# A change to a kernel

A Trainium2 kernel in raw Bass. Each change is traced through the code before it is run; then its result is given, and at the end why.

## The inputs

From the reference program:

~~~python
kernel_name = 'mk_adaln_d4_jaxref_r8_15a42c'
~~~

The reference program's inputs, by name, type and shape:

~~~text
L0_attn_x: float32 [16, 256, 256]
L0_attn_log_decay: float32 [16]
L0_attn_Wq: float32 [256, 256]
L0_attn_Wk: float32 [256, 256]
L0_attn_Wv: float32 [256, 256]
L0_attn_Wo: float32 [256, 256]
L0_attn_Wg1: float32 [256, 16]
L0_attn_Wg2: float32 [16, 256]
L0_attn_norm_w: float32 [256]
L0_ffn_lut: float32 [16]
L0_ffn_gate_idx: int32 [688, 256]
L0_ffn_up_idx: int32 [688, 256]
L0_ffn_down_idx: int32 [256, 688]
L0_c: float32 [16, 256]
L0_wmod: float32 [256, 1536]
L1_attn_Wq: float32 [256, 256]
L1_attn_Wk: float32 [256, 256]
L1_attn_Wv: float32 [256, 256]
L1_attn_Wo: float32 [256, 256]
L1_attn_lq1: float32 [8]
L1_attn_lk1: float32 [8]
L1_attn_lq2: float32 [8]
L1_attn_lk2: float32 [8]
L1_ffn_gate_w: float32 [8, 256]
L1_ffn_expert_w: float32 [8, 256, 256]
L1_ffn_expert_b: float32 [8, 256]
L1_c: float32 [16, 256]
L1_wmod: float32 [256, 1536]
L2_attn_B: float32 [128, 256]
L2_attn_C: float32 [256, 128]
L2_attn_D: float32 [256]
L2_ffn_weight: float32 [256, 256]
L2_ffn_lora_A: float32 [8, 16, 256]
L2_ffn_lora_B: float32 [8, 256, 16]
L2_ffn_router_w: float32 [8, 256]
L2_c: float32 [16, 256]
L2_wmod: float32 [256, 1536]
L3_attn_w_qkv: float32 [256, 768]
L3_attn_w_out: float32 [256, 256]
L3_attn_decay_param: float32 [16]
L3_ffn_select_weight: float32 [8, 256, 8]
L3_ffn_select_mean_diff: float32 [8, 256]
L3_ffn_imp_center: float32 [8]
L3_ffn_imp_slope: float32 [8]
L3_ffn_lora_update: float32 [8, 256, 8]
L3_ffn_lora_degen: float32 [8, 256, 8]
L3_ffn_bias_w: float32 [8, 256]
L3_ffn_debias_w: float32 [8, 256]
L3_c: float32 [16, 256]
L3_wmod: float32 [256, 1536]
~~~

## The kernel

This version passes the check below. Parts that the changes do not touch are left out, as marked.

~~~python
import math
from contextlib import ExitStack
import numpy as np
import concourse.bass as bass
from concourse import mybir
F32 = mybir.dt.float32
BF16 = mybir.dt.bfloat16
I32 = mybir.dt.int32
ALU = mybir.AluOpType
ACT = mybir.ActivationFunctionType
AX = mybir.AxisListType
P = 128
B = 16
T = 256
TT = T // P
D = 256
KH = D // P
LAYERS = 4
SECTIONS = 6
LN_EPS = 1e-5
HEADS = 16
HD = D // HEADS
INTER = 688
FT = -(-INTER // P)
LUT = 16
# ... lines 26 to 33 left out
class Idx:
    def __init__(self, reg, off):
        self.reg, self.off = reg, off
    def __add__(self, k):
        return Idx(self.reg, self.off + k)
    def __sub__(self, k):
        return Idx(self.reg, self.off - k)
    @property
    def n(self):
        return self.off if self.reg is None else self.reg + self.off
    @property
    def par(self):
        return self.off % 2
    @property
    def ok(self):
        return self.reg is not None or 0 <= self.off < B
class Sig:
    def __init__(self, sem, base, per):
        self.sem, self.base, self.per = sem, base, per
    def __call__(self, b, k=None):
        k = self.per if k is None else k
        if b.reg is None:
            v = self.base + self.per * b.off + k
            assert v > 0
            return self.sem, v
        return self.sem, b.reg * self.per + (self.base + self.per * b.off + k)
class Signals:
    def __init__(self, sig):
# ... lines 62 to 67 left out
        self.bias_ps, self.clip, self.den_ps, self.e, self.ed = \
            sig("bias_ps"), sig("clip"), sig("den_ps"), sig("e"), sig("ed")
# ... lines 70 to 83 left out
        self.parts, self.pick, self.picked, self.prob, self.pv = \
            sig("parts"), sig("pick"), sig("picked"), sig("prob"), sig("pv")
# ... lines 86 to 97 left out
def slots(eng, slot, first, steady, last):
    lo, hi = steady
    assert lo % 2 == 0 and hi % 2 == 0 and hi > lo
    for i in range(first, lo):
# ... lines 102 to 107 left out
def layout(**inputs):
# ... lines 109 to 113 left out
    out["c"] = np.ascontiguousarray(np.stack([two(a[f"L{i}_c"].T) for i in range(LAYERS)], 1))
    out["wmod"] = np.stack([a[f"L{i}_wmod"] for i in range(LAYERS)])
    ident = np.eye(P, dtype=f)
    out["ident"] = ident
# ... lines 118 to 136 left out
    out["l0_idx"] = np.concatenate([two(a["L0_ffn_gate_idx"].T).reshape(P, -1), two(a["L0_ffn_up_idx"].T).reshape(P, -1),
                                    down.reshape(P, -1)], 1)
    out["l0_lut"] = a["L0_ffn_lut"]
    out["iota"] = np.arange(16, dtype=f)
# ... lines 141 to 151 left out
    out["ident_b"] = ident.astype(bf)
# ... lines 153 to 175 left out
def build(nc, ins, y_out, first=0, last=8):
    ctx = ExitStack()
    with ctx:
        def sem(name):
            return ctx.enter_context(nc.semaphore(name))
        taken = {}
        def sb(name, shape, dt=F32, stack=ctx):
            taken[stack] = taken.get(stack, 0) + math.prod(shape[1:]) * (2 if dt == BF16 else 4)
            return stack.enter_context(nc.sbuf_tensor(name, shape, dt))
        common = ["stat_raw", "stat", "rstd_raw", "rstd", "xn", "xT", "h", "hfree", "y", "x"]
        per_phase = {
            "L0_attn": {"q_ps": 1, "k_ps": 1, "v_ps": 1, "q": 1, "k": 1, "v": 1, "kg": 1, "qdec": 1, "kdec": 1,
                        "gate_ps": 1, "state_ps": 1, "gate": 1, "state": 1, "score": 8, "prob": 8, "pv": 8, "oT": 1,
                        "otok_ps": 2, "u": 2, "sq": 1, "ms": 1, "rn_raw": 1, "rn": 1, "og": 1, "ogT_ps": 1, "ogT": 1,
                        "y_ps": 1, "pick": 1, "picked": 1},
# ... lines 191 to 199 left out
            "L3_attn": {"q_ps": 1, "k_ps": 1, "q": 1, "k": 1, "eq": 1, "ek": 1, "v": 1, "scan": 1, "sumk": 1,
                        "num": 1, "qs": 1, "den_ps": 1, "clip": 1, "rden": 1, "o": 1, "y_ps": 1},
# ... lines 202 to 210 left out
        for p in range(first, last):
# ... lines 212 to 215 left out
        def ga_loaded(pl, b):
            v = 16 * (B // 2) * pl + 16 * (b.off // 2 + 1)
            return ga_in[b.par], v if b.reg is None else b.reg * 8 + v
        x_in = [sem("x_in_first"), sem("x_in_rest")]
        const_in = sem("const_in")
        idx_in = sem("idx_in")
        wmod_in = [sem("wmod_in0"), sem("wmod_in1")]
        ga_scr = sem("ga_scratch")
        w_in = [sem(f"w_in_{p}") for p in range(8)]
        out_done = sem("out_done")
        mod_sems = {n: sem("mod_" + n) for n in ("silu", "rows_ps", "rows", "col_ps", "col", "sign", "clip", "both", "ga")}
        X = sb("X", [P, B, TT, D])
        ident = sb("ident", [P, P])
        cT = sb("cT", [P, LAYERS, KH, B])
        scT = sb("scT", [P, LAYERS, KH, B])
        modT = sb("modT", [P, 2 * LAYERS, 2, KH, B])
# ... lines 232 to 238 left out
        zero = sb("zero", [P, 1])
# ... lines 240 to 250 left out
        y_sb = [sb(f"y_sb{i}", [P, TT, D]) for i in range(2)]
        ga_dram = nc.dram_tensor("ga_dram", (2 * LAYERS, B, D), F32, kind="Internal").ap()
        PS = ctx.enter_context(nc.psum_tensor("PS", [P, 8, 512], F32))
        half_set = sem("half_set")
        kmask_in = [sem("kmask_in0"), sem("kmask_in1")]
        setup = {n: sem("set_" + n) for n in ("exp", "wo", "zero", "decay", "pads", "dexp", "dsum", "ddec",
# ... lines 257 to 259 left out
        work = ExitStack()
# ... lines 261 to 265 left out
        work = ExitStack()
# ... lines 267 to 272 left out
        work = ExitStack()
# ... lines 274 to 284 left out
        l3_mx, l3_ht, l3_oms = wbuf("l3_mx", [NS + E, T]), wbuf("l3_ht", [P, TT, D]), wbuf("l3_oms", [P, TT])
        l3_n, l3_z, l3_zz = sb("l3_n", [E, T], F32, work), sb("l3_z", [E, T], F32, work), sb("l3_zz", [NS + E, T], F32, work)
        l3_ez, l3_ee, l3_y1 = sb("l3_ez", [P, TT, E], F32, work), sb("l3_ee", [P, TT, E], F32, work), sb("l3_y1", [P, TT, D], F32, work)
        work.close()
        lut_w = sb("lut_w", [P, 2 * KH * INTER + FT * D])
        l2_dd_set = sem("l2_dd_set")
        ffn_size = max(taken[w] for w in taken if w is not ctx)
# ... lines 292 to 299 stand in the diff
        l2_b = sb("l2_b", [P, KH, P], F32, work)
        l2_c = sb("l2_c", [P, D], F32, work)
        l2_d = sb("l2_d", [P, KH], F32, work)
        l2_dd = sb("l2_dd", [P, KH, P], F32, work)
        l2_st = [sb(f"l2_st{i}", [P, T], F32, work) for i in range(2)]
        work.close()
        work = ExitStack()
        l0_pick = sb("l0_pick", [P, 2 * KH * INTER + FT * D], F32, work)
        l0_idx = sb("l0_idx", [P, 2 * KH * INTER + FT * D], I32, work)
        kmask = wbuf("l0_kmask", [P, 8, KH, T])
# ... lines 310 to 325 left out
        l0_lut = sb("l0_lut", [P, LUT], F32, work)
        iota = sb("iota", [P, LUT], F32, work)
        qT, kT = wbuf("l0_qT", [P, KH, T]), wbuf("l0_kT", [P, KH, T], 1)
        vpad = wbuf("l0_vpad", [P, TT, HEADS, 32])
# ... lines 330 to 337 left out
        work = ExitStack()
# ... lines 339 to 359 left out
        before = taken[work] - 4 * (3 * T + 2 * FT * T) + 9 * 1024
        work = ExitStack()
        sb("before", [P, before // 4], F32, work)
# ... lines 363 to 365 left out
        work = ExitStack()
# ... lines 367 to 381 left out
        def xb(b):
            return X[:, bass.ds(b.n, 1), :, :].rearrange("p a t d -> p (a t) d")
        def has(pl, b):
            return pl > 0 or b.ok
        def ln_stats(dve, pl, s, b):
            if pl == 0:
                if b.reg is None and b.off < 4:
                    dve.wait_ge(x_in[0], 16)
                else:
                    dve.wait_ge(x_in[1], 16)
# ... lines 392 to 401 left out
        def ln_rstd(pool, pl, s, b):
# ... lines 403 to 405 left out
            pool.tensor_tensor(rs[b.par][:, :], mv[b.par][:, :, 1], eps[:, 0:TT], ALU.add).then_inc(s.rstd_raw.sem, 1)
# ... lines 407 to 416 left out
        def ln_transpose(pe, pl, s, b):
# ... lines 418 to 420 left out
            for kh in range(KH):
                for t in range(TT):
                    last_ = pe.transpose(PS[:, 0, kh * T + t * P:kh * T + (t + 1) * P],
                                         xn[b.par][:, t, kh * P:(kh + 1) * P], ident[:, :])
            last_.then_inc(s.xT.sem, 1)
        def modulate(act, pl, s, b):
            sub = first + pl
# ... lines 428 to 430 left out
            for kh in range(KH):
                last_ = act.activation(hT[b.par][:, kh, :], PS[:, 0, kh * T:(kh + 1) * T], ACT.Identity,
                                       bias=modT[:, sub, 0, kh, bass.ds(b.n, 1)],
                                       scale=modT[:, sub, 1, kh, bass.ds(b.n, 1)])
            last_.then_inc(s.h.sem, 1)
        def gate_load(sp, pl, s, b):
            if has(pl, b - 2):
                sp.wait_ge(*s.y(b - 2))
            sp.dma_start(ga_sb[b.par][:, :], ga_dram[first + pl, bass.ds(b.n, 1), :].rearrange("a d -> (a d)")
                         .partition_broadcast(P)).then_inc(ga_in[b.par], 16)
        def gated(dve, pl, s, b, out_ps):
# ... lines 442 to 444 left out
            dve.tensor_tensor(y_sb[b.par][:, :, :], out_ps, ga_sb[b.par][:, :].unsqueeze(1).broadcast_to([P, TT, D]),
                              ALU.mult).then_inc(s.y.sem, 1)
        def add_to_x(pool, pl, s, b):
            pool.wait_ge(*s.y(b))
            pool.tensor_tensor(xb(b), xb(b), y_sb[b.par][:, :, :], ALU.add).then_inc(s.x.sem, 1)
        def psum_free(pe, pl):
            if pl > 0:
                pe.wait_ge(*sigs[pl - 1].y(Idx(None, B - 1)))
            elif first > 0:
                mod_done(pe)
        def memory_free(eng, pl):
            if pl > 0:
                if first + pl == 1:
                    eng.wait_ge(*sigs[pl - 1].x(Idx(None, B - 1)))
            elif first > 0:
                mod_done(eng)
        def mod_done(eng):
            eng.wait_ge(ga_scr, 16 * LAYERS)
            eng.wait_ge(mod_sems["col"], LAYERS)
        begun = {}
        depth = lambda step, pl: (2 if step in (ln_stats, ln_rstd) else 1) + (1 if first + pl == 2 else 0)
        def ahead(step, eng, pl, i, k):
            b = i + k
            if b.reg is not None or b.off < B:
                if b.ok and (b.reg is not None or b.off >= begun.get((step, pl), 0)):
                    step(eng, pl, sigs[pl], b)
            elif i.off < B and pl + 1 < len(sigs) and b.off - B < depth(step, pl + 1):
                step(eng, pl + 1, sigs[pl + 1], Idx(None, b.off - B))
                begun[step, pl + 1] = b.off - B + 1
        M = mod_sems
        def mod_tensor(pe):
            pe.wait_ge(const_in, 16 * n_const)
            pe.wait_ge(M["silu"], 1)
            for i in range(LAYERS):
                pe.wait_ge(wmod_in[i % 2], 16 * (i // 2 + 1))
                if i:
                    pe.wait_ge(M["rows"], i)
                for n in range(3):
                    for kh in range(KH):
                        last_ = pe.matmul(PS[0:B, 1 + n, :], scT[:, i, kh, :], wmod[i % 2][:, kh, n * 512:(n + 1) * 512],
                                          start=kh == 0, stop=kh == KH - 1)
                last_.then_inc(M["rows_ps"], 1)
                pe.wait_ge(M["rows"], i + 1)
                if i:
                    pe.wait_ge(M["col"], i)
                for sub in range(2):
                    for c in range(2):
# ... lines 492 to 508 stand in the diff
                dve.wait_ge(M["col_ps"], i + 1)
                cols = PS[:, 4, 0:8 * B].rearrange("p (s c k) -> p s c k", s=2, c=2)
# ... lines 511 to 533 stand in the diff
            return PS[0:rows, i, :]
        def kmask_ready(b):
            v = 16 * 8 * (b.off // 2 + 1)
            return kmask_in[b.par], v if b.reg is None else b.reg * 64 + v
        def l0a_tensor(pe, pl, s):
            psum_free(pe, pl)
            pe.wait_ge(w_in[0], 16 * len(weights[0]))
            pe.wait_ge(setup["wo"], 1)
            pe.wait_ge(setup["pads"], 1)
            def project(b):
                h = hT[b.par]
                pe.wait_ge(*s.h(b))
                if b.reg is not None or b.off >= 1:
# ... lines 547 to 563 left out
                for kh in range(KH):
                    last_ = pe.matmul(PS[0:HD, 2, D:D + T], l0_wg1[:, kh, :], h[:, kh, :], start=kh == 0, stop=kh == 1)
                last_.then_inc(s.hfree.sem, 1)
            def gate_state(b):
# ... lines 568 to 574 left out
                for m in range(KH):
                    last_ = pe.matmul(bank(2)[:, m * D:(m + 1) * D], kdec[b.par][:, m * P:(m + 1) * P],
                                      vpad[b.par][:, 0, 8 * m:8 * m + 8, :], start=True, stop=True)
                last_.then_inc(s.state_ps.sem, 1)
            def values(b, u):
# ... lines 580 to 583 left out
                o = PS[:, 6 + g // 2, (g % 2 * 2 + t) * P:(g % 2 * 2 + t + 1) * P]
# ... lines 585 to 588 left out
                for j in range(4):
                    last_ = pe.matmul(o[32 * j:32 * j + 32], vpad[b.par][:, t, 4 * g + j, :], prob[u % 4][:, j, :],
                                      start=t == 0, stop=True)
                last_.then_inc(s.pv.sem, 1)
            def by_token(b):
                pe.wait_ge(*s.oT(b))
                for t in range(TT):
                    for g in range(4):
                        last_ = pe.transpose(bank(3 + t)[:, g * P:(g + 1) * P], oT[:, g, t, :], ident[:, :])
                    last_.then_inc(s.otok_ps.sem, 1)
            def normed_T(b):
                pe.wait_ge(*s.og(b))
                for kh in range(KH):
                    for t in range(TT):
                        last_ = pe.transpose(bank(3)[:, kh * T + t * P:kh * T + (t + 1) * P],
                                             og_sb[:, t, kh * P:(kh + 1) * P], ident[:, :])
# ... lines 605 to 639 left out
            def t_scores(b, u):
# ... lines 641 to 649 left out
                for j in range(4):
                    h = 4 * g + j
                    last_ = pe.matmul(bank(3 + u % 3)[:, j * P:(j + 1) * P], kmask[b.par][:, h % 8, h // 8, t * P:(t + 1) * P],
# ... lines 653 to 655 left out
        def l0a_scalar(act, pl, s):
# ... lines 657 to 663 left out
            def slot(i):
                b = i
                if b.ok:
# ... lines 667 to 678 left out
                    act.activation(vpad[b.par][:, :, :, 0:HD].rearrange("p t h e -> p (t h) e"),
# ... lines 680 to 686 left out
                    act.activation(g1T[b.par][:, :], PS[0:HD, 2, D:D + T], ACT.Copy).then_inc(s.kg.sem, 1)
                if (i - 1).ok:
# ... lines 689 to 691 left out
                    act.activation(oT[:, :, :, :].rearrange("p g t c -> p (g t c)"), PS[:, 6:8, :].rearrange("p a n -> p (a n)"),
                                   ACT.Copy).then_inc(s.oT.sem, 1)
                if (i - 2).ok:
                    act.wait_ge(*s.ogT_ps(i - 2))
                    if (i - 3).ok:
                        act.wait_ge(*s.y_ps(i - 3))
                    act.activation(ogT_sb[:, :, :].rearrange("p k t -> p (k t)"), bank(3), ACT.Copy).then_inc(s.ogT.sem, 1)
                if b.ok:
                    act.wait_ge(*s.gate_ps(b))
                    act.activation(gate[b.par][:, :, :].rearrange("p t d -> p (t d)"), bank(1), ACT.Tanh, scale=0.5)\
# ... lines 702 to 714 stand in the diff
            last_.then_inc(setup["wo"], 1)
            dve.wait_ge(setup["exp"], 1)
# ... lines 717 to 729 stand in the diff
                        dve.wait_ge(*s.otok_ps(b, t + 1))
                        if t == 0:
                            dve.wait_ge(*s.gate(b))
                            if (b - 1).ok:
                                dve.wait_ge(*s.sq(b - 1))
                        dve.scalar_tensor_tensor(u_sb[:, t, :].rearrange("p (h e) -> p h e", e=HD),
                                                 gate[b.par][:, t, :].rearrange("p (h e) -> p h e", e=HD), 1.0,
                                                 bank(3 + t).rearrange("p (h e) -> p h e", e=32)[:, :, 0:HD],
                                                 ALU.add, ALU.mult).then_inc(s.u.sem, 1)
# ... lines 739 to 756 left out
                if not (i - 1).ok and (i - 2).ok:
                    mean_square(i - 2)
                    norm(i - 2)
                ahead(ln_apply, dve, pl, i, 1)
                if i.ok:
                    dve.wait_ge(*s.state_ps(i))
# ... lines 763 to 768 stand in the diff
            def mean_square(b):
                dve.wait_ge(*s.sq(b))
                if (b - 1).ok:
                    dve.wait_ge(*s.rn(b - 1))
                dve.tensor_reduce(ms_sb[:, :], sq_sb[:, :, :].rearrange("p t (h e) -> p (t h) e", e=HD), AX.X, ALU.add)\
                   .then_inc(s.ms.sem, 1)
            def norm(b):
                dve.wait_ge(*s.rn(b))
                if (b - 1).ok:
                    dve.wait_ge(*s.ogT_ps(b - 1))
                dve.tensor_tensor(og_sb[:, :, :].rearrange("p t (h e) -> p (t h) e", e=HD),
                                  u_sb[:, :, :].rearrange("p t (h e) -> p (t h) e", e=HD),
                                  ms_sb[:, :].unsqueeze(2).broadcast_to([P, TT * HEADS, HD]), ALU.mult).then_inc(s.og.sem, 1)
# ... lines 782 to 788 stand in the diff
                ahead(ln_rstd, pool, pl, i, 2)
                if (i - 2).ok:
                    b = i - 2
                    pool.wait_ge(*s.u(b))
                    pool.tensor_tensor(sq_sb[:, :, :], u_sb[:, :, :], u_sb[:, :, :], ALU.mult).then_inc(s.sq.sem, 1)
                    pool.wait_ge(*s.ms(b))
                    pool.tensor_tensor(ms_sb[:, :], ms_sb[:, :], eps_sum[:, 0:TT * HEADS], ALU.add).then_inc(s.rn_raw.sem, 1)
# ... lines 796 to 805 left out
                if i.ok:
                    pool.wait_ge(*s.pick(i))
                    pool.tensor_tensor(lut_w[:, :], lut_w[:, :], l0_pick[:, :], ALU.add).then_inc(s.picked.sem, 1)
# ... lines 809 to 811 left out
        def l0a_sync(sp, pl, s, i):
            if i.ok:
                sp.wait_ge(*s.k(i))
                for r in range(8):
                    sp.dma_start(kmask[i.par][16 * r:16 * r + 16, r, :, :], kT[0][16 * r:16 * r + 16, :, :])\
                      .then_inc(kmask_in[i.par], 16)
        gate_w = lut_w[:, 0:KH * INTER].rearrange("p (k n) -> p k n", k=KH)
        up_w = lut_w[:, KH * INTER:2 * KH * INTER].rearrange("p (k n) -> p k n", k=KH)
        down_w = lut_w[:, 2 * KH * INTER:].rearrange("p (m d) -> p m d", m=FT)
        rows_of = lambda m: min(P, INTER - m * P)
        def l0f_tensor(pe, pl, s):
            psum_free(pe, pl)
            def slot(i):
                if i.ok:
                    pe.wait_ge(*s.h(i))
                    for m in range(FT):
# ... lines 828 to 832 left out
                        for n, w in enumerate((gate_w, up_w)):
                            for kh in range(KH):
                                last_ = pe.matmul(PS[0:r, 1 + m % 3, n * T:(n + 1) * T], w[:, kh, m * P:m * P + r],
# ... lines 836 to 858 left out
        def l0f_scalar(act, pl, s):
            memory_free(act, pl)
            def slot(i):
                if i.ok:
                    for m in range(FT):
# ... lines 864 to 869 left out
                        act.activation(act_sb[m % 3][0:r, :], PS[0:r, 1 + m % 3, 0:T], ACT.Silu).then_inc(s.gate.sem, 1)
# ... lines 871 to 875 left out
        def l0f_vector(dve, pl, s):
            memory_free(dve, pl)
            def slot(i):
# ... lines 879 to 881 left out
                if i.ok:
                    for m in range(FT):
# ... lines 884 to 887 left out
                        dve.tensor_tensor(hid[i.par][0:r, m, :], act_sb[m % 3][0:r, :], PS[0:r, 1 + m % 3, T:2 * T],
# ... lines 889 to 895 left out
        def l3a_tensor(pe, pl, s):
            psum_free(pe, pl)
            pe.wait_ge(w_in[6], 16 * len(weights[6]))
            def slot(i):
# ... lines 900 to 911 left out
                if (i - 1).ok:
                    b = i - 1
                    pe.wait_ge(*s.qs(b))
                    if (b - 1).ok:
                        pe.wait_ge(*s.clip(b - 1))
# ... lines 917 to 944 left out
        def l3a_vector(dve, pl, s):
            memory_free(dve, pl)
            def slot(i):
                ahead(ln_stats, dve, pl, i, 2)
                ahead(ln_apply, dve, pl, i, 1)
                if i.ok:
                    for n, done, ready in ((0, s.q, s.eq), (1, s.k, s.ek)):
# ... lines 952 to 955 left out
                        dve.scalar_tensor_tensor(l3_qk[n][:, :, :].rearrange("p k t -> p (k t)"), l3_e[n][:, :], 1.0, l3_r[n][:, :],
                                                 ALU.min, ALU.add).then_inc(done.sem, 1)
                    dve.wait_ge(*s.k(i))
                    for m in range(KH):
                        last_ = dve.tensor_tensor_scan(l3_sk[:, m, :], l3_dec[:, m:m + 1].broadcast_to([P, T]), l3_qk[1][:, m, :],
                                                       0.0, ALU.mult, ALU.add)
# ... lines 962 to 966 left out
                    for m in range(KH):
                        last_ = dve.tensor_tensor_scan(l3_skv[:, m, :], l3_dec[:, m:m + 1].broadcast_to([P, T]), l3_kv[:, m, :],
                                                       0.0, ALU.mult, ALU.add)
                    last_.then_inc(s.scan.sem, 1)
                if (i - 1).ok:
# ... lines 972 to 975 left out
                    dve.tensor_scalar(l3_den[:, :], bank(4), EPS_DEN, None, ALU.max).then_inc(s.clip.sem, 1)
                    dve.wait_ge(*s.clip(b))
# ... lines 978 to 983 left out
            dve.tensor_scalar(l3_dec[:, :], l3_dec[:, :], 1.0, None, ALU.add).then_inc(setup["dsum"], 1)
# ... lines 985 to 1012 left out
        def logit_bank(pl):
            return bank(7 if PHASES[first + pl] == "L2_ffn" else 5)
# ... lines 1015 to 1023 left out
        def first_of(dve, link, vals, top, one):
            link(dve.tensor_reduce(top, vals, AX.X, ALU.max))
            link(dve.tensor_tensor(rt_eq[:, :, :], vals, top.unsqueeze(2).broadcast_to([P, TT, E]), ALU.is_equal))
            link(dve.tensor_tensor(rt_eq[:, :, :], rt_eq[:, :, :], rank[:, :, :], ALU.mult))
            link(dve.tensor_reduce(rt_r[:, :], rt_eq[:, :, :], AX.X, ALU.max))
            link(dve.tensor_tensor(one, rank[:, :, :], rt_r[:, :].unsqueeze(2).broadcast_to([P, TT, E]), ALU.is_equal))
        def route(dve, pl, s, b):
            n = [0]
            def link(ins):
                n[0] += 1
                ins.then_inc(s.rt.sem, 1)
# ... lines 1035 to 1039 left out
            link(dve.scalar_tensor_tensor(rt_l[:, :, :], rt_o[:, 0], -BIG, rt_l[:, :, :], ALU.mult, ALU.add))
# ... lines 1041 to 1045 left out
            link(dve.tensor_scalar(rt_w[:, 0, :], rt_e[:, :], 1.0, None, ALU.add))
# ... lines 1047 to 1050 left out
            dve.tensor_tensor(rt_g[b.par][:, :, :], rt_o[:, 0], rt_o[:, 1], ALU.add).then_inc(s.g.sem, 1)
        def route_exp(act, pl, s, b):
            act.wait_ge(*s.ed(b))
            if PHASES[first + pl] == "L3_ffn":
# ... lines 1055 to 1057 left out
        def gates_T(pe, pl, s, b, bk):
# ... lines 1059 to 1061 left out
            for t in range(TT):
                last_ = pe.transpose(PS[0:E, bk, t * P:(t + 1) * P], rt_g[b.par][:, t, :], ident[:, :])
            last_.then_inc(s.gT_ps.sem, 1)
        def gates_T_copy(act, pl, s, b, bk):
            act.wait_ge(*s.gT_ps(b))
            act.activation(rt_gT[:, :], PS[0:E, bk, 0:T], ACT.Copy).then_inc(s.gT.sem, 1)
# ... lines 1068 to 1116 left out
        def l1f_vector(dve, pl, s):
            memory_free(dve, pl)
            dve.wait_ge(w_in[3], 16 * len(weights[3]))
            def slot(i):
                b = i
                ahead(ln_stats, dve, pl, i, 2)
                if b.ok:
                    n = 0
                    for q in range(4):
                        for e in range(2):
                            for t in range(TT):
# ... lines 1128 to 1138 left out
                                dve.scalar_tensor_tensor(l1_acc[b.par][:, t, :], bank(1 + (2 * q + t) % 4)[:, e * D:(e + 1) * D],
                                                         rt_g[b.par][:, t, x_:x_ + 1], l1_acc[b.par][:, t, :],
                                                         ALU.mult, ALU.add).then_inc(s.acc.sem, 1)
# ... lines 1142 to 1232 left out
        def l3f_tensor(pe, pl, s):
# ... lines 1234 to 1241 left out
            def slot(i):
# ... lines 1243 to 1262 left out
                if (i - 2).ok:
# ... lines 1264 to 1267 left out
                    pe.matmul(PS[0:NS + E, 7, 0:T], l3_e72[:, :], rt_gT[:, :], start=True, stop=True).then_inc(s.se_ps.sem, 1)
# ... lines 1269 to 1297 left out
        def l3f_scalar(act, pl, s):
            memory_free(act, pl)
            act.wait_ge(setup["f_set"], 1)
            def slot(i):
                if i.ok:
# ... lines 1303 to 1307 left out
                    act.activation(l3_sq[0:NS, :], PS[0:NS, 1, 0:T], ACT.Square, bias=l3_c1[:, 0:1]).then_inc(s.sq.sem, 1)
# ... lines 1309 to 1324 left out
        def l3f_vector(dve, pl, s):
# ... lines 1326 to 1337 left out
            dve.tensor_reduce(l3_md2[:, :], l3_mdsq[:, :], AX.X, ALU.add).then_inc(f, 1)
            dve.wait_ge(f, 2)
            dve.tensor_tensor(l3_c0[:, :], l3_c0[:, :], l3_tail[:, :], ALU.add).then_inc(setup["f_set"], 1)
            dve.wait_ge(setup["f_set"], 1)
            def slot(i):
                ahead(ln_apply, dve, pl, i, 1)
                if (i - 1).ok:
                    b = i - 1
                    dve.wait_ge(*s.hfree(b))
                    dve.tensor_scalar(l3_n[:, :], PS[0:E, 3, T:2 * T], l3_md2[:, 0:1], None, ALU.add).then_inc(s.zr.sem, 1)
# ... lines 1348 to 1350 left out
                    dve.tensor_tensor(l3_n[:, :], l3_n[:, :], PS[0:E, 3, 0:T], ALU.mult).then_inc(s.zr.sem, 1)
# ... lines 1352 to 1362 left out
                if (i - 2).ok:
# ... lines 1364 to 1367 left out
                    dve.tensor_tensor(l3_zz[:, :], PS[0:NS + E, 7, 0:T], l3_mx[b.par][:, :], ALU.mult).then_inc(s.zz.sem, 1)
                if (i - 1).ok:
                    b = i - 1
                    n = [0]
                    def link(ins):
                        n[0] += 1
                        ins.then_inc(s.tk.sem, 1)
# ... lines 1375 to 1379 left out
                    dve.tensor_scalar(l3_oms[b.par][:, :], rt_m[:, 0, :], -1.0, 1.0, ALU.mult, ALU.add).then_inc(s.oms.sem, 1)
                    dve.tensor_tensor(rt_g[b.par][:, :, :], rt_o[:, 0], rt_m[:, 0, :].unsqueeze(2).broadcast_to([P, TT, E]),
                                      ALU.mult).then_inc(s.g.sem, 1)
                if (i - 2).ok:
# ... lines 1384 to 1387 left out
                    for t in range(TT):
                        dve.scalar_tensor_tensor(l3_y1[:, t, :], l3_ht[b.par][:, t, :], l3_oms[b.par][:, t:t + 1],
                                                 bank(4)[:, t * D:(t + 1) * D], ALU.mult, ALU.add).then_inc(s.y1.sem, 1)
# ... lines 1391 to 1409 left out
        def l1a_tensor(pe, pl, s):
# ... lines 1411 to 1527 left out
            def normed_T(b):
# ... lines 1529 to 1531 left out
                for kh in range(KH):
                    for t in range(TT):
                        last_ = pe.transpose(bank(4)[:, kh * T + t * P:kh * T + (t + 1) * P],
                                             l1_og[:, t, kh * P:(kh + 1) * P], ident[:, :])
# ... lines 1536 to 1577 left out
        def l1a_scalar(act, pl, s):
# ... lines 1579 to 1581 left out
            def copy_maxT(b, half_):
# ... lines 1583 to 1585 left out
                act.activation(maxT[half_][:, :], PS[0:48, 1, :].bitcast(BF16)[:, 0:T], ACT.Copy).then_inc(s.mT.sem, 1)
# ... lines 1587 to 1636 left out
        def l1a_vector(dve, pl, s):
# ... lines 1638 to 1643 left out
            dve.tensor_reduce(lam[:, 0:2], lam_p[:, :, :], AX.X, ALU.add).then_inc(setup["a_dot"], 1)
# ... lines 1645 to 1648 left out
            def maxima(b, gg):
                for n in range(3):
# ... lines 1651 to 1656 left out
                    dve.tensor_reduce(to, src, AX.X, ALU.max, negate=True).then_inc(s.max.sem, 1)
# ... lines 1658 to 1667 left out
            def subtract(b):
                dve.wait_ge(*s.u(b))
                pair = l1_t[:, :, :, :].rearrange("p q (h two) e -> p (q h) two e", two=2)
                dve.scalar_tensor_tensor(l1_att[:, :, :], pair[:, :, 1, :], lam[:, 2:3], pair[:, :, 0, :], ALU.mult, ALU.add)\
                   .then_inc(s.att.sem, 1)
            def slot(i):
                ahead(ln_stats, dve, pl, i, 3)
                for k in range(8):
# ... lines 1676 to 1681 left out
                    if (i - 1).ok:
# ... lines 1683 to 1685 left out
                        if k == 5:
                            dve.wait_ge(*s.sq(b))
                            dve.tensor_reduce(l1_ms[:, :], l1_sq[:, :, :], AX.X, ALU.add).then_inc(s.ms.sem, 1)
# ... lines 1689 to 1708 left out
        def l1a_pool(pool, pl, s):
# ... lines 1710 to 1712 left out
            def split_qk(b):
# ... lines 1714 to 1717 left out
                pool.tensor_tensor(qk_parts[b.par][:, 1, :, :], qk_rest[:, :, :], zero[:, :].unsqueeze(1).broadcast_to([P, 2, KH * T]), ALU.add).then_inc(s.split.sem, 1)
# ... lines 1719 to 1721 left out
            def split_max(b, half_):
# ... lines 1723 to 1725 left out
                nil = zero[:, :].unsqueeze(1).unsqueeze(1).broadcast_to([P, TT, 2, 8])
# ... lines 1727 to 1731 left out
                pool.tensor_tensor(part(0), m, nil, ALU.add).then_inc(s.msplit.sem, 1)
# ... lines 1733 to 1735 left out
                pool.tensor_tensor(part(1), rest, nil, ALU.add).then_inc(s.msplit.sem, 1)
                pool.wait_ge(*s.msplit(b, 3 * half_ + 3))
                pool.tensor_tensor(part(2), rest, part(1), ALU.subtract).then_inc(s.mparts.sem, 1)
            def slot(i):
# ... lines 1740 to 1744 left out
                if (i - 1).ok:
# ... lines 1746 to 1749 left out
                    pool.tensor_tensor(l1_ms[:, :], l1_ms[:, :], eps_sum1[:, 0:TT * HEADS], ALU.add).then_inc(s.rn_raw.sem, 1)
# ... lines 1751 to 1764 left out
        def l1a_stack_sync(sp, pl, s, i):
            if i.reg is None and i.off == 0:
# ... lines 1767 to 1771 left out
            for pr in range(2):
# ... lines 1773 to 1779 left out
                sp.dma_start(QS[i.par][r0:r0 + 3, :, pr, :], ins["no_max"]).then_inc(stack_in[i.par], 16)
# ... lines 1781 to 1791 left out
        def l2a_tensor(pe, pl, s):
# ... lines 1793 to 1795 left out
            def slot(i):
                b = i
                if b.ok:
# ... lines 1799 to 1801 left out
                    for kh in range(KH):
                        last_ = pe.matmul(PS[:, 1, 0:T], l2_b[:, kh, :], hT[b.par][:, kh, :], start=kh == 0, stop=kh == 1)
                    last_.then_inc(s.state_ps.sem, 1)
                ahead(ln_transpose, pe, pl, i, 1)
                if b.ok:
# ... lines 1807 to 1809 left out
                    for t in range(TT):
                        o = PS[:, 2 + b.par, t * D:(t + 1) * D]
# ... lines 1812 to 1817 left out
        def l2a_scalar(act, pl, s):
            memory_free(act, pl)
            def slot(i):
                if i.ok:
# ... lines 1822 to 1824 left out
                    act.activation(l2_st[i.par][:, :], PS[:, 1, 0:T], ACT.Tanh).then_inc(s.state.sem, 1)
                ahead(modulate, act, pl, i, 1)
            slots(act, slot, -1, (2, 14), B - 1)
        def l2a_vector(dve, pl, s):
            memory_free(dve, pl)
            dve.wait_ge(w_in[4], 48)
            for kh in range(KH):
                last_ = dve.tensor_scalar(l2_dd[:, kh, :], ident[:, :], l2_d[:, kh:kh + 1], None, ALU.mult)
            last_.then_inc(l2_dd_set, 1)
            def slot(i):
                ahead(ln_stats, dve, pl, i, 2)
                ahead(ln_apply, dve, pl, i, 1)
                if i.ok:
                    dve.wait_ge(*s.hfree(i))
                    gated(dve, pl, s, i, PS[:, 2 + i.par, :].rearrange("p (t d) -> p t d", t=TT))
            slots(dve, slot, -2, (2, 14), B - 1)
        def plain_pool(pool, pl, s):
            memory_free(pool, pl)
            def slot(i):
# ... lines 1844 to 1846 left out
                if first + pl == 1 and i.reg is None and i.off == 0 and pl + 1 < len(sigs):
# ... lines 1848 to 1853 left out
        consts = [(ident[:, :], ins["ident"]), (rank[:, :, :], ins["rank"]), (cT[:, :, :, :], ins["c"])]
        n_const = len(consts)
        rows = lambda x: x.partition_broadcast(P)
        weights = {0: [(l0_w[n][:, :, :], ins["l0_w" + n]) for n in "qkvo"] + [
            (l0_wg1[:, :, :], ins["l0_wg1"]), (l0_wg2[:, :], ins["l0_wg2"]), (l0_ld[:, :], rows(ins["l0_ld"])),
            (l0_ld_col[:, :], ins["l0_ld_col"]), (l0_ld_row[:, :], rows(ins["l0_ld_row"])), (l0_nw[:, :], ins["l0_nw"]),
            (l0_age[:, :], ins["l0_age"]), (causal[:, :], ins["causal"]), (count[:, :], ins["count"]), (left[:, :], ins["left"]),
            (l0_own[:, :], ins["l0_own"].rearrange("p k d -> p (k d)")),
            (l0_lut[:, :], rows(ins["l0_lut"])), (iota[:, :], rows(ins["iota"]))],
            1: [],
            2: [(l1_w[n][:, :, :], ins["l1_w" + n]) for n in "qkvo"] + [
                (lam_v[:, :, :, :], rows(ins["lam_v"])), (ident_b[:, :], ins["ident_b"]), (later4[:, :, :], ins["later4"]),
                (earlier4[:, :, :], ins["earlier4"])],
            3: [(l1_we[:, :, :, :], ins["l1_we"]), (l1_gw[:, :, :], ins["l1_gw"]), (l1_eb[:, :], ins["l1_eb"])],
            5: [(l2_la[:, :, :], ins["l2_la"]), (l2_w[:, :, :], ins["l2_w"]), (l2_rw[:, :, :], ins["l2_rw"]),
                (l2_lb[:, :], ins["l2_lb"]), (l2_sel[:, :], ins["l2_sel"])],
            7: [(l3_sw[:, :, :], ins["l3_sw"]), (l3_up[:, :, :], ins["l3_up"]), (l3_md[:, :, :], ins["l3_md"]),
                (l3_db[:, :, :], ins["l3_db"]), (l3_mdr[:, :], ins["l3_mdr"]), (l3_cs[:, :], ins["l3_cs"]), (l3_dg[:, :], ins["l3_dg"]),
                (l3_blk[:, :], ins["l3_blk"]), (l3_own[:, :], ins["l3_own"]), (l3_e72[:, :], ins["l3_e72"]),
                (l3_tail[:, :], ins["l3_tail"]), (l3_one[:, :], ins["l3_one"])],
            6: [(l3_wqkv[:, :, :], ins["l3_wqkv"]), (l3_wo[:, :, :], ins["l3_wo"]), (l3_same[:, :], ins["l3_same"]),
                (l3_dec[:, :], ins["l3_dec"])],
            4: [(l2_b[:, :, :], ins["l2_b"]), (l2_c[:, :], ins["l2_c"]), (l2_d[:, :], ins["l2_d"])]}
        @block.sync
        def _(sp):
            for to, src in consts:
                sp.dma_start(to, src).then_inc(const_in, 16)
# ... lines 1881 to 1887 stand in the diff
            mod_sync(sp)
            if first:
                for to, src in weights[first]:
                    sp.dma_start(to, src).then_inc(w_in[first], 16)
            if first == 0:
                sp.dma_start(l0_idx[:, :], ins["l0_idx"]).then_inc(idx_in, 16)
            for p in range(first, last):
                pl = p - first
                if p == 0:
                    sp.wait_ge(setup["pads"], 1)
                def slot(i):
# ... lines 1899 to 1902 left out
                    if i.reg is None and i.off == 1 and pl + 1 < len(sigs):
# ... lines 1904 to 1914 left out
                    if p == last - 1 and (i - 2).ok:
                        o = i - 2
                        sp.wait_ge(*sigs[pl].x(o))
                        sp.dma_start(y_out[bass.ds(o.n, 1)].rearrange("a (t p) d -> p (a t) d", p=P), xb(o)).then_inc(out_done, 16)
                slots(sp, slot, -1 if p == 2 else 0, (4, 14), B - 1)
            for o in (Idx(None, B - 2), Idx(None, B - 1)):
                sp.wait_ge(*sigs[-1].x(o))
                sp.dma_start(y_out[bass.ds(o.n, 1)].rearrange("a (t p) d -> p (a t) d", p=P), xb(o)).then_inc(out_done, 16)
            sp.wait_ge(out_done, 16 * B)
        @block.gpsimd
        def _(pool):
            pool.memset(eps[:, :], LN_EPS)
            pool.memset(zero[:, :], 0.0)
# ... lines 1928 to 1933 stand in the diff
        @block.scalar
        def _(act):
            mod_scalar(act)
            act.wait_ge(M["col"], LAYERS)
            for p in range(first, last):
                scalar_of[p](act, p - first, sigs[p - first])
        @block.vector
        def _(dve):
            mod_vector(dve)
            for p in range(first, last):
                vector_of[p](dve, p - first, sigs[p - first])
        @block.tensor
        def _(pe):
            mod_tensor(pe)
            for p in range(first, last):
                tensor_of[p](pe, p - first, sigs[p - first])
def declare_and_build(nc, arrays, first=0, last=8):
    ins = {k[3:]: nc.dram_tensor(k, v.shape, mybir.dt.from_np(v.dtype), kind="ExternalInput").ap() for k, v in arrays.items()}
    out = nc.dram_tensor("y_out", (B, T, D), F32, kind="ExternalOutput").ap()
    build(nc, ins, out, first, last)
# ... lines 1954 to 1961 left out
~~~

## The check

Each version is built for the chip and then run in the instruction-level simulator with its race detector on. The run must end, and the outputs must be finite and agree with the reference within bounds. A version can fail by a data race, a semaphore race, a deadlock, NaN or inf, wrong values, a read of memory that it has not written, or a refusal by the build. The simulator fills memory that was never written with NaN and refuses most reads of bytes that still belong to an earlier tile.

## Change 1, to the kernel above

~~~diff
--- before.py
+++ after.py
@@ -292,8 +292,8 @@
         beyond = ffn_size - 4 * (2 * KH * INTER + FT * D)
         work = ExitStack()
         wmod = [sb(f"wmod{i}", [P, KH, SECTIONS * D], F32, work) for i in range(2)]
-        mrow = [sb(f"mrow{i}", [B, SECTIONS, D], F32, work) for i in range(2)]
-        gtmp = sb("gtmp", [B, 3, 2, D], F32, work)
+        mrow = sb("mrow", [B, SECTIONS, D], F32, work)
+        g_out = sb("g_out", [B, 2, D], F32, work)
         work.close()
         work = ExitStack()
         sb(f"beyond{len(taken)}", [P, beyond // 4], F32, work)
@@ -492,17 +492,17 @@
                         for kh in range(KH):
                             at = ((sub * 2 + c) * KH + kh) * B
                             last_ = pe.transpose(PS[:, 4, at:at + B],
-                                                 mrow[i % 2][:, 3 * sub + c, kh * P:(kh + 1) * P], ident[0:B, 0:B])
+                                                 mrow[:, 3 * sub + c, kh * P:(kh + 1) * P], ident[0:B, 0:B])
                 last_.then_inc(M["col_ps"], 1)
         def mod_scalar(act):
             act.wait_ge(const_in, 16 * n_const)
             act.activation(scT[:, :, :, :], cT[:, :, :, :], ACT.Silu).then_inc(M["silu"], 1)
             for i in range(LAYERS):
                 act.wait_ge(M["rows_ps"], i + 1)
-                if i >= 2:
-                    act.wait_ge(M["col_ps"], i - 1)
-                    act.wait_ge(M["both"], i - 1)
-                act.activation(mrow[i % 2][:, :, :].rearrange("p s d -> p (s d)"), PS[0:B, 1:4, :].rearrange("p a n -> p (a n)"),
+                if i:
+                    act.wait_ge(M["col_ps"], i)
+                    act.wait_ge(M["both"], i)
+                act.activation(mrow[:, :, :].rearrange("p s d -> p (s d)"), PS[0:B, 1:4, :].rearrange("p a n -> p (a n)"),
                                ACT.Copy).then_inc(M["rows"], 1)
         def mod_vector(dve):
             for i in range(LAYERS):
@@ -511,23 +511,26 @@
                 to = modT[:, 2 * i:2 * i + 2, :, :, :].rearrange("p s c k b -> p s c (k b)")
                 dve.tensor_copy(to[:, :, 0, :], cols[:, :, 0, :])
                 dve.tensor_scalar(to[:, :, 1, :], cols[:, :, 1, :], 1.0, None, ALU.add).then_inc(M["col"], 1)
-                g = mrow[i % 2][:, 2:SECTIONS:3, :]
+                g = mrow[:, 2:SECTIONS:3, :]
+                size, twice = y_sb[0][0:B], y_sb[1][0:B]
+                dve.scalar_tensor_tensor(size, g, -1.0, g, ALU.mult, ALU.max).then_inc(M["sign"], 1)
+                dve.tensor_scalar(twice, g, 0.0, 2.0, ALU.is_ge, ALU.mult).then_inc(M["both"], 1)
+                dve.wait_ge(M["sign"], i + 1)
+                dve.tensor_scalar(size, size, 0.25, None, ALU.max).then_inc(M["clip"], 1)
+                dve.wait_ge(M["clip"], i + 1)
+                dve.wait_ge(M["both"], i + 1)
                 if i:
                     dve.wait_ge(ga_scr, 16 * i)
-                dve.scalar_tensor_tensor(gtmp[:, 0], g, -1.0, g, ALU.mult, ALU.max).then_inc(M["sign"], 1)
-                dve.tensor_scalar(gtmp[:, 1], g, 0.0, 2.0, ALU.is_ge, ALU.mult).then_inc(M["both"], 1)
-                dve.wait_ge(M["sign"], i + 1)
-                dve.tensor_scalar(gtmp[:, 0], gtmp[:, 0], 0.25, None, ALU.max).then_inc(M["clip"], 1)
-                dve.wait_ge(M["clip"], i + 1)
-                dve.wait_ge(M["both"], i + 1)
-                dve.scalar_tensor_tensor(gtmp[:, 2], gtmp[:, 1], -1.0, gtmp[:, 0], ALU.add, ALU.mult).then_inc(M["ga"], 1)
+                dve.scalar_tensor_tensor(g_out[:, :, :], twice, -1.0, size, ALU.add, ALU.mult).then_inc(M["ga"], 1)
         def mod_sync(sp):
             for i in range(LAYERS):
                 if i >= 2:
                     sp.wait_ge(M["rows_ps"], i - 1)
                     sp.dma_start(wmod[i % 2][:, :, :], ins["wmod"][i].rearrange("(k p) n -> p k n", p=P)).then_inc(wmod_in[i % 2], 16)
+                if i == 3:
+                    sp.dma_start(X[:, 4:B], ins["x"][4:B].rearrange("b t p d -> p b t d")).then_inc(x_in[1], 16)
                 sp.wait_ge(M["ga"], i + 1)
-                sp.dma_start(ga_dram[2 * i:2 * i + 2].rearrange("s b d -> b s d"), gtmp[:, 2]).then_inc(ga_scr, 16)
+                sp.dma_start(ga_dram[2 * i:2 * i + 2].rearrange("s b d -> b s d"), g_out[:, :, :]).then_inc(ga_scr, 16)
             sp.wait_ge(ga_scr, 16 * LAYERS)
         LOOP0 = (4, 14)
         def bank(i, rows=P):
@@ -702,13 +705,14 @@
                        .then_inc(s.gate.sem, 1)
                 ahead(modulate, act, pl, i, 1)
             slots(act, slot, -1, LOOP0, B + 1)
+        def l0a_pads(pool):
+            for i in range(2):
+                pool.memset(kmask[i][:, :, :, :], 0.0)
+                last_ = pool.memset(vpad[i][:, :, :, :], 0.0)
+            last_.then_inc(setup["pads"], 1)
+            pool.memset(lut_w[:, :], 0.0).then_inc(setup["zero"], 1)
         def l0a_vector(dve, pl, s):
             memory_free(dve, pl)
-            dve.wait_ge(ga_scr, 16 * LAYERS)
-            for i in range(2):
-                dve.memset(kmask[i][:, :, :, :], 0.0)
-                last_ = dve.memset(vpad[i][:, :, :, :], 0.0)
-            last_.then_inc(setup["pads"], 1)
             dve.wait_ge(w_in[0], 16 * len(weights[0]))
             for m in range(KH):
                 last_ = dve.tensor_scalar(l0_wo_n[:, m, :], l0_w["o"][:, m, :], l0_nw[:, m:m + 1], HD ** 0.5, ALU.mult, ALU.mult)
@@ -717,13 +721,15 @@
             dve.tensor_tensor(l0_decay[:, :, :], l0_decay[:, :, :], causal[:, :].unsqueeze(1).broadcast_to([P, HEADS, P]),
                               ALU.mult).then_inc(setup["decay"], 1)
             dve.wait_ge(idx_in, 16)
+            def pick(i):
+                if (i - 1).ok:
+                    dve.wait_ge(*s.picked(i - 1))
+                dve.tensor_scalar(l0_pick[:, :], l0_idx[:, :], iota[:, bass.ds(i.n, 1)], l0_lut[:, bass.ds(i.n, 1)],
+                                  ALU.is_equal, ALU.mult).then_inc(s.pick.sem, 1)
             def slot(i):
                 ahead(ln_stats, dve, pl, i, 2)
-                if i.ok:
-                    if (i - 1).ok:
-                        dve.wait_ge(*s.picked(i - 1))
-                    dve.tensor_scalar(l0_pick[:, :], l0_idx[:, :], iota[:, bass.ds(i.n, 1)], l0_lut[:, bass.ds(i.n, 1)],
-                                      ALU.is_equal, ALU.mult).then_inc(s.pick.sem, 1)
+                if i.ok and (i.reg is not None or i.off > 0):
+                    pick(i)
                 if (i - 2).ok:
                     b = i - 2
                     for t in range(TT):
@@ -763,6 +769,8 @@
                     if (i - 2).ok:
                         dve.wait_ge(*s.pv(i - 2))
                     dve.tensor_tensor(state[i.par][:, :], bank(2), l0_own[:, :], ALU.mult).then_inc(s.state.sem, 1)
+                if i.reg is None and i.off == 0:
+                    pick(i)
                 if (i - 2).ok:
                     dve.wait_ge(*s.y_ps(i - 2))
                     gated(dve, pl, s, i - 2, bank(4).rearrange("p (t d) -> p t d", t=TT))
@@ -782,7 +790,6 @@
             slots(dve, slot, -2, LOOP0, B + 1)
         def l0a_pool(pool, pl, s):
             memory_free(pool, pl)
-            pool.memset(lut_w[:, :], 0.0).then_inc(setup["zero"], 1)
             pool.wait_ge(setup["zero"], 1)
             pool.wait_ge(setup["exp"], 1)
             def slot(i):
@@ -1881,7 +1888,6 @@
             for i in range(2):
                 sp.dma_start(wmod[i][:, :, :], ins["wmod"][i].rearrange("(k p) n -> p k n", p=P)).then_inc(wmod_in[i], 16)
             sp.dma_start(X[:, 0:4], ins["x"][0:4].rearrange("b t p d -> p b t d")).then_inc(x_in[0], 16)
-            sp.dma_start(X[:, 4:B], ins["x"][4:B].rearrange("b t p d -> p b t d")).then_inc(x_in[1], 16)
             if first == 0:
                 for to, src in weights[first]:
                     sp.dma_start(to, src).then_inc(w_in[first], 16)
@@ -1928,6 +1934,8 @@
             pool.memset(eps_sum[:, :], 4 * HD * LN_EPS)
             pool.memset(eps_sum1[:, :], HD * LN_EPS)
             pool.memset(half[:, :], -0.5).then_inc(half_set, 1)
+            if first == 0:
+                l0a_pads(pool)
             pool.wait_ge(half_set, 1)
             for p in range(first, last):
                 pool_of.get(p, plain_pool)(pool, p - first, sigs[p - first])
~~~

### Trace

1. The diff, hunk by hunk.
- Hunk 1: `mrow` becomes one buffer; `gtmp` [B,3,2,D] is replaced by `g_out` [B,2,D]; the scope shrinks.
- Hunk 2: PE transposes read the single `mrow`; the ACT copy waits `col_ps >= i`, `both >= i`.
- Hunk 3: `mod_vector` uses `y_sb[0][0:B]`, `y_sb[1][0:B]` as scratch; the `ga_scr` wait moves in front of the `g_out` write; the `X[:, 4:B]` load moves into `mod_sync` at `i == 3`.
- Hunk 4: the `kmask`, `vpad`, `lut_w` memsets move to `l0a_pads` on GpSimd; `dve.wait_ge(ga_scr, 16 * LAYERS)` leaves `l0a_vector`.
- Hunks 5, 6: `pick(0)` moves late into slot 0.
- Hunk 7: the `lut_w` memset leaves `l0a_pool`.
- Hunk 8: the early X load is removed.
- Hunk 9: `l0a_pads(pool)` runs at the start of the GpSimd program.

2. Single `mrow`. Does the ACT write of layer i overtake a reader of layer i-1? Readers: the PE transposes (`col_ps`, last transpose), the `size` op (`M["sign"]`) and the `twice` op (`M["both"]`). For i = 1, 2, 3 ACT waits `col_ps >= i` and `both >= i`. `both` sits on the later of the two DVE readers. The old code also used `both` only, and the Trainium skill, "PSUM — Partial Sum Buffer", states the VectorE queue is strict FIFO. DVE reads `mrow` after `col_ps >= i + 1`, which PE raises after `rows >= i + 1`. Cycle test: ACT i needs `both` i from DVE layer i-1, which needs `col_ps` i, which needs `rows` i from ACT i-1. The chain runs backwards only.

3. `y_sb` as scratch. Shape [16,2,256] equals `g`'s [16,2,256]; all start at partition 0. Layer i+1's write of `size` follows layer i's read in the `ga` op on the same engine, with two instructions between. In phase 0, `gated` on DVE writes `y_sb` many instructions later, over all 128 partitions, before `add_to_x` reads after `s.y(b)`. Read-after-write pairs carry `sign`, `clip`, `both` waits. Nothing fails here.

4. `g_out`. The write of layer i waits `ga_scr >= 16 * i`; at that time only i stores can have been issued, since store i needs `ga >= i + 1`. The count is unambiguous.

5. X load. At i = 3 SP waits `rows_ps >= 2`, loads `wmod[1]`, then X. `ln_stats` waits `x_in[1] >= 16` after `mod_vector` ends; no dependency of the mod phase on it. `X` lives in `ctx`, aliasing nothing.

6. Aliasing of the moved memsets. `wmod`, `mrow`, `g_out` are allocated in a `work` scope opened after `lut_w`, then closed. The scope holding `l0_pick`, `l0_idx`, `kmask` opens afterwards at the same base; the printed lines show no `beyond` padding in it. Per partition: `wmod` is 2 × 2 × 1536 × 4 = 24576 bytes, `mrow` 6144, `g_out` 2048, total 32768. Before the change: 24576 + 12288 + 6144 = 43008. `l0_pick` holds 2·2·688 + 6·256 = 4288 floats = 17152 bytes; `l0_idx` the same, together 34304. `kmask` starts at 34304. The old mod region reached 43008 and overlapped `kmask`, which explains the removed `ga_scr` wait. The new region ends at 32768, below 34304, so `kmask` and `vpad` are clear of it. `lut_w` lies before the base. Whether it overlaps earlier closed scopes does not matter yet: those phases start later.

7. What the mod region still overlaps. `l0_pick` covers bytes 0 to 17152: `wmod` only. `l0_idx` covers 17152 to 34304: the tail of `wmod[1]`, `mrow` (24576 to 30720), `g_out` (30720 to 32768). The `l0_idx` load is issued after `mod_sync(sp)`, whose last line is `sp.wait_ge(ga_scr, 16 * LAYERS)`. That implies `ga >= 4`, hence `col_ps >= 4`, so all readers of `wmod`, `mrow` and `g_out` are done. DVE writes `l0_pick` only after `dve.wait_ge(idx_in, 16)`, which inherits this order. The phase-0 weights loaded early lie after `kmask`, past 34304.

8. What else went with the removed `ga_scr` wait. `l0_wo_n` and `l0_decay` writes on DVE now precede it; their declarations are left out, but everything after `l0_idx` in that scope is beyond the mod region. `gate_load` reads `ga_dram` from SP after `mod_sync`. The wait guarded nothing further that is printed.

9. `setup["pads"]` on GpSimd. Order: `kmask[0]`, `vpad[0]`, `kmask[1]`, `vpad[1]` (increments `pads`). Consumers: SP `wait_ge(setup["pads"], 1)` before the `kmask` DMAs; PE the same wait. Does the increment on the fourth memset cover the first three? The Trainium skill, "GPSIMD Engine Reference", says each core serves its own 16 partitions and starts the next instruction once its share of the previous one is finished, and completion needs all eight cores. All four memsets span 128 partitions, so the last completing implies each core finished the earlier ones. The existing `half_set` increment covers `eps` and `zero` the same way. GpSimd memset on SBUF is legal.

10. ACT writes `vpad[b.par][:, :, :, 0:HD]` against the memset. The waits before it are left out; the signals include `v_ps`, and PE runs `project` only after `pe.wait_ge(setup["pads"], 1)`, so any read of PE's result orders ACT behind the memsets, as before with the DVE producer. The semaphore and its single increment are unchanged.

11. `lut_w`. The memset increments `setup["zero"]` once; `pool.wait_ge(setup["zero"], 1)` remains before the adds. Only one increment exists.

12. `pick` order. `LOOP0 = (4, 14)`, so slot 0 is static. Slot 0: pick skipped at the top, issued after `state(0)`, value 1. Slot 1: waits `picked(0)`, value 2. Slot 5 runs in the loop (`i.reg` set), slot 15 statically: 16 picks, counts unchanged. Can the delay deadlock? GpSimd slot 0 waits `pick(0)`; DVE before it needs `ln_apply(1)` (rstd of 1, GpSimd slot -1) and `state_ps(0)`. That needs `kdec`, whose producer is left out; lines 796 to 805 may hold GpSimd work, and they precede the `pick` wait in the slot. Lines 809 to 811 are not guessed at. No cycle follows from printed lines.

13. Weighing. No certain fault was found. The riskiest new access is the early GpSimd memset of `kmask` during the mod phase, closed by the byte count 32768 < 34304; next is the `l0_idx` load over `g_out`, closed by `sp.wait_ge(ga_scr, 16 * LAYERS)`. Residual risk lies in same-engine write-after-read on `y_sb` and `both` covering the `sign` read. The version is expected to pass.

Verdict before the run: it passes the check (chance of passing: 77 in 100).

### Result

The version failed with a data race.

~~~text
RaceCondition: Single-core race (core 0)
WRITE(y_sb0) without proper synchronization with prior op READ(y_sb0) which is DVE instruction #6, but this WRITE is only synchronized with DVE instructions through #5.
Prior Instruction I-5024 : DVE TensorScalarPtr wait:S[mod_both]>=1 out=[dt.float32@g_out_set:[[512, 16], [1, 512]]] in=[dt.float32@y_sb1_set:[[512, 16], [1, 512]], -1, dt.float32@y_sb0_set:[[512, 16], [1, 512]]] op0=AluOpType.add reverse0=False op1=AluOpType.mult reverse1=False apply_transpose=False is_tensor_scalar_addr=False is_scalar_tensor_tensor=True is_tensor_tensor_scan=False negate_second_output=False  update:S[mod_ga]++1
Current Instruction I-5028 : DVE TensorScalarPtr out=[dt.float32@y_sb0_set:[[512, 16], [1, 512]]] in=[dt.float32@mrow_set+512:[[1536, 16], [768, 2], [1, 256]], -1, dt.float32@mrow_set+512:[[1536, 16], [768, 2], [1, 256]]] op0=AluOpType.mult reverse0=False op1=AluOpType.max reverse1=False apply_transpose=False is_tensor_scalar_addr=False is_scalar_tensor_tensor=True is_tensor_tensor_scan=False negate_second_output=False  update:S[mod_sign]++1
~~~

## Trying a fix

The message pairs two DVE instructions. The prior one, I-5024, is the `M["ga"]` operation of layer 0: it reads `y_sb0` and `y_sb1` and is DVE #6. The current one, I-5028, is layer 1's first scratch write, `size`, synchronized only through #5, the clip that layer 0's `clip` wait covers. The change moved the `ga_scr` wait from before the `size` write to just before the `g_out` write. The old position ordered all scratch writes behind the previous layer's final read, through its store. Program order on DVE does not supply this. The repair must show that read complete before either scratch write; `twice` over `y_sb1` has the same hazard. A wait on `M["ga"]` before `size` covers both and leaves the store wait late. Phase 0's later `y_sb` writes already follow `idx_in`, loaded after all four stores.

~~~diff
--- before.py
+++ after.py
@@ -514,4 +514,6 @@
                 g = mrow[:, 2:SECTIONS:3, :]
                 size, twice = y_sb[0][0:B], y_sb[1][0:B]
+                if i:
+                    dve.wait_ge(M["ga"], i)
                 dve.scalar_tensor_tensor(size, g, -1.0, g, ALU.mult, ALU.max).then_inc(M["sign"], 1)
                 dve.tensor_scalar(twice, g, 0.0, 2.0, ALU.is_ge, ALU.mult).then_inc(M["both"], 1)
~~~

Before layer i writes scratch, exactly i `ga` increments have been issued, so waiting for i proves that the last read finished and cannot wait on a later instruction. Both scratch buffers are covered, space is unchanged, and the next increment is ordered after the wait. The remaining risk is a second fault hidden by this early stop, chiefly in the moved `pick(0)` or the early GpSimd memsets, whose partners are partly left out. Passing is more likely than not. Chance of passing: 85 in 100.

The patched version passed the check.

The pass confirms that the one added wait closes the reported race and that no further fault shows in this check, the moved `pick(0)` and GpSimd memsets included; it was not run on a chip. The patch cures the fault: DVE waits for the reader itself. It gives up only the overlap between layer 0's `ga` operation and layer 1's scratch writes, since layers 2 and 3 were already ordered by another chain, given below; every other line of the change stays. No other printed place needs mending.

## Why change 1 failed

The rule comes from the message: the detector counts a same-engine write on DVE as ordered after a read only where a wait or an explicit drain covers the reader. Program order and instructions in between do not count. For layer 1, the pair in the message, `col_ps` does not help, because it comes by way of `rows`, `both` and `col`, and `wmod[1]` was loaded before `mod_sync`, so nothing on the way waits for `ga`. Layers 2 and 3 are different. SP issues their `wmod` loads after `sp.wait_ge(M["ga"], i + 1)` of the layer before, and PE waits for those loads in `wmod_in` before it can raise `rows_ps` and `col_ps`. So `col_ps` does reach the previous layer's `ga` read there, and the race is in layer 1 alone.

Before the change, `dve.wait_ge(ga_scr, 16 * i)` gave the protection, since each `ga_dram` store is issued after `sp.wait_ge(M["ga"], i + 1)`. The Trainium skill, "VectorE: DVE Perf Modes", reports stale same-engine reads directly after a write, which one intervening DVE operation removes. Here a write follows a read with two operations between, so harm on a chip is unclear.

The trace in hindsight. Step 3 went wrong: "Layer i+1's write of `size` follows layer i's read in the `ga` op on the same engine, with two instructions between." The two instructions, the `tensor_copy` and the `M["col"]` operation, are counted correctly, but issue order was taken for completion order. The step's "Nothing fails here" is therefore false. Following the waits before layer 1's `M["sign"]` operation back through the other engines would have shown none that reaches `ga`.

Step 4 examined the moved `dve.wait_ge(ga_scr, 16 * i)` only at its new place, for `g_out`. It did not ask what the wait guarded at its old place, directly above the scratch writes. Step 13 listed "same-engine write-after-read on `y_sb`" as residual risk and still forecast a pass.

Step 2 let the wait on `both` cover the earlier `sign` read. The patched version keeps those lines and passes. The byte counts of steps 6 and 7 (32768, 43008, 34304) recount correctly.

To carry over. When a wait moves down inside a loop that reuses scratch buffers, list every write it used to precede and find for each a wait that reaches the previous trip's last reader. In raw Bass under this race detector, sitting on DVE's queue does not order one compute instruction's write after another's read.
